# A change to a kernel

A Trainium2 kernel in Tile. Each change is traced through the code before it is run; then its result is given, and at the end why.

## The inputs

From the reference program:

~~~python
kernel_name = 'mk_decoder_postln_d2_seqx_r4_229e72'
~~~

The reference program's inputs, by name, type and shape:

~~~text
x: float32 [4, 512, 256]
ctx_1024: float32 [4, 1601, 256]
fside_1xSxS2_0: float32 [1, 512, 1601]
mask_BxS2_if1: int32 [4, 1601]
L0_attn_theta_K: float32 [256, 256]
L0_attn_theta_V: float32 [256, 256]
L0_attn_theta_Q: float32 [256, 256]
L0_attn_W0: float32 [256, 256]
L0_attn_b0: float32 [256]
L0_xattn_W1: float32 [256, 256]
L0_xattn_b1: float32 [256]
L0_xattn_W2: float32 [256, 256]
L0_xattn_b2: float32 [256]
L0_ffn_Wr: float32 [256, 8]
L0_ffn_br: float32 [8]
L0_ffn_Wi: float32 [8, 256, 1024]
L0_ffn_bi: float32 [8, 1024]
L0_ffn_Wg: float32 [8, 256, 1024]
L0_ffn_bg: float32 [8, 1024]
L0_ffn_Wo: float32 [8, 1024, 256]
L0_ffn_bo: float32 [8, 256]
L0_ffn_gamma: float32 [8, 256]
L0_ffn_beta: float32 [8, 256]
L1_attn_w_qkv: float32 [768, 256]
L1_attn_w_out: float32 [256, 256]
L1_xattn_Wq: float32 [256, 256]
L1_xattn_bq: float32 [256]
L1_xattn_Wk: float32 [256, 256]
L1_xattn_bk: float32 [256]
L1_xattn_Wv: float32 [256, 256]
L1_xattn_bv: float32 [256]
L1_xattn_Wo: float32 [256, 256]
L1_xattn_bo: float32 [256]
L1_ffn_ln_gamma: float32 [256]
L1_ffn_ln_beta: float32 [256]
L1_ffn_fc1_q: int32 [256, 1024]
L1_ffn_fc1_scales: float32 [2, 1024]
L1_ffn_fc1_bias: float32 [1024]
L1_ffn_fc2_q: int32 [1024, 256]
L1_ffn_fc2_scales: float32 [8, 256]
L1_ffn_fc2_bias: float32 [256]
~~~

## The kernel

This version passes the check below. Parts that the changes do not touch are left out, as marked.

~~~python
import math
from contextlib import ExitStack, contextmanager
import concourse.bass as bass
import concourse.tile as tile
from concourse import mybir
from concourse.masks import make_identity
from concourse._compat import with_exitstack
F32 = mybir.dt.float32
I32 = mybir.dt.int32
BF16 = mybir.dt.bfloat16
AF = mybir.ActivationFunctionType
ALU = mybir.AluOpType
AX = mybir.AxisListType
PSUM = bass.MemoryType.PSUM
P = 128
B, S, D = 4, 512, 256
S2 = 1601
NT = S // P
NKT = (S2 + P - 1) // P
KLAST = S2 - (NKT - 1) * P
E, FF = 8, 1024
NF = FF // P
NH, HD = 16, 16
# ... lines 24 to 29 left out
def kn_of(kt):
    return P if kt < NKT - 1 else KLAST
@with_exitstack
def decoder(ctx: ExitStack, tc: tile.TileContext, a: dict, out: bass.AP):
# ... lines 34 to 38 left out
    def psum_stage(n, pairs=3):
        with tc.tile_pool(name=f"psA{n}", bufs=pairs, space=PSUM) as pa:
            with tc.tile_pool(name=f"psB{n}", bufs=8 - 2 * pairs, space=PSUM) as pb:
# ... lines 42 to 45 left out
    def bank():
        return psum["B"].tile([P, 512], F32, tag="bank", name="bank")
# ... lines 48 to 59 left out
    def weight(pool, name):
        src = a[name]
        t = pool.tile([P, 2, src.shape[1]], F32, tag=name, name=name)
        nc.sync.dma_start(t, src.rearrange("(c p) n -> p c n", p=P))
        return t
# ... lines 65 to 88 left out
    def normalize(dst, r):
        mv = moments(r)
        rs = rstd_of(mv, eps5)
        for t in range(NT):
            nc.vector.tensor_scalar(
                dst[:, t, :], r[:, t, :], mv[:, t, 0:1], rs[:, t : t + 1], ALU.subtract, ALU.mult
# ... lines 95 to 145 left out
        ps = wide()
# ... lines 147 to 153 left out
    def to_xT(b):
        nc.scalar.copy(xT[b], transposed(x[b]))
    def mm(ps, terms):
        n = len(terms)
        for i, (l, r) in enumerate(terms):
            nc.tensor.matmul(ps, l, r, start=(i == 0), stop=(i == n - 1))
    ph2in = ExitStack()
    p2in = ph2in.enter_context(tc.tile_pool(name="p2in", bufs=1))
    with (
        psum_stage(2, 2),
        tc.tile_pool(name="p1w", bufs=1) as p1w,
        tc.tile_pool(name="p1", bufs=2) as p1,
        ExitStack() as ordered,
    ):
        thK = weight(p1w, "thKT")
        thQ = weight(p1w, "thQT")
        thV = weight(p1w, "thVT")
        thKr = weight(p1w, "thK")
        w0T = weight(p1w, "w0T")
# ... lines 173 to 176 left out
        ps = wide()
        for c in range(2):
            mm(ps[:, c, :D], [(thKr[:, e, c * P : (c + 1) * P], w0T[:, e, :]) for e in range(2)])
        nc.vector.tensor_tensor(merged, ps[:, :, :D], thV, ALU.subtract)
        b0b = p1w.tile([P, D], F32, tag="b0b", name="b0b")
        ps = bank()
        mm(ps[:, :D], [(ones, b0)])
        nc.vector.tensor_copy(b0b, ps[:, :D])
        w1 = weight(p2in, "w1")
        w2T = weight(p2in, "w2T")
        b1 = column(p2in, "b1")
        b2 = column(p2in, "b2")
        fs = p2in.tile([P, NT, S2], F32, tag="fs", name="fs")
        nc.sync.dma_start(fs, a["fside"].rearrange("o (t p) k -> p (o t) k", p=P))
        def load_ctxT(pool, b):
            t = pool.tile([P, 2, S2], F32, tag="ctxT", name="ctxT")
            nc.sync.dma_start(t, a["ctxT"][b].rearrange("(c p) k -> p c k", p=P))
            return t
        KHALF = (NKT + 1) // 2
        def load_ctx(b):
            ta = p2in.tile([P, KHALF, D], F32, tag="ctxa", name="ctxa")
            nc.sync.dma_start(ta, a["ctx"][b, : KHALF * P].rearrange("(t p) d -> p t d", p=P))
            tb = p2in.tile([P, NKT - KHALF, D], F32, tag="ctxb", name="ctxb")
            n = (NKT - 1) * P
            nc.sync.dma_start(
                tb[:, : NKT - 1 - KHALF, :],
                a["ctx"][b, KHALF * P : n].rearrange("(t p) d -> p t d", p=P),
            )
            nc.sync.dma_start(tb[:KLAST, NKT - 1 - KHALF, :], a["ctx"][b, n:])
            return [ta[:, k, :] for k in range(KHALF)] + [tb[:, k, :] for k in range(NKT - KHALF)]
        ctx_first = (load_ctxT(p2in, 0), load_ctx(0))
        ROWS = E * B * S
        xs = tc.dram_tile((ROWS, D), F32, name="xs")
# ... lines 210 to 217 left out
        def ttt(b):
# ... lines 219 to 221 left out
            for n, w in (("kT", thK), ("qT", thQ)):
                ps = wide()
                for o in range(2):
                    mm(ps[:, o, :], [(w[:, c, o * P : (o + 1) * P], xT[b][:, c, :]) for c in range(2)])
                t = p1.tile([P, 2, S], F32, tag=n, name=n)
                nc.scalar.copy(t, ps)
                kq.append(t)
# ... lines 229 to 233 left out
            for i in range(NT):
# ... lines 235 to 237 left out
                for w, t in enumerate((kT, qT)):
                    mm(ps[:, w, n], [(kT[:, c, blk], t[:, c, n]) for c in range(2)])
# ... lines 240 to 247 left out
            for l in range(1, NLEV):
                pt = bank()
# ... lines 250 to 252 left out
                nc.scalar.copy(back, pt.rearrange("p (j q) -> p j q", q=P))
                pa = bank()
                for j in range(NT):
                    mm(pa[:, j * P : (j + 1) * P], [(dg[:, j, :], inv[:, j, :])])
# ... lines 257 to 261 left out
                pc = bank()
                for j in range(NT):
                    mm(pc[:, j * P : (j + 1) * P], [(back[:, j, :], mid[:, j, :])])
# ... lines 265 to 269 left out
            def out_of(j):
                ps = bank()
                mm(
# ... lines 273 to 277 left out
            for j in range(NT):
                blk = slice(j * P, (j + 1) * P)
                ps = bank()
                mm(
# ... lines 282 to 289 left out
                ps = bank()
                mm(ps[:, :D], [(inv[:, j, :], rs[:, j, :])])
                nc.scalar.copy(z[:, j, :], ps[:, :D])
# ... lines 293 to 299 left out
        while going:
# ... lines 301 to 304 left out
            if waiting and len(going) < 2 and turn >= 7:
                going.append(ttt(waiting.pop(0)))
# ... lines 307 to 313 left out
    BLK = 2 * P
    NDYN = 2 * B * S // BLK - 1
    ys = tc.dram_tile(((E + NDYN) * BLK, D), F32, name="ys")
    def load_expert(e, names, pool):
        ts = []
        for name in names:
# ... lines 320 to 322 left out
            else:
                nc.gpsimd.indirect_dma_start(
                    t, None, a[name], bass.IndirectOffsetOnAxis(ap=e, axis=0)
                )
            ts.append(t)
# ... lines 328 to 331 left out
    wr = weight(prt, "Wr")
# ... lines 333 to 335 left out
    before = prt.tile([P, P], F32, tag="before", name="before")
# ... lines 337 to 373 left out
    def route(b):
        ps = bank()
        pl = ps[:, : NT * E].rearrange("p (t e) -> p t e", e=E)
        for t in range(NT):
            blk = slice(t * P, (t + 1) * P)
            mm(pl[:, t, :], [(xT[b][:, c, blk], wr[:, c, :]) for c in range(2)] + [(ones, br)])
# ... lines 380 to 413 left out
        ps = bank()
        pr = ps[:, : NT * E]
        mm(
# ... lines 417 to 426 left out
        for other, dst in ((pr.rearrange("p (t e) -> p t e", e=E), ranks), (i8, eks)):
# ... lines 428 to 430 left out
            nc.vector.tensor_reduce(
                dst[:, mine], own.rearrange("p k t e -> p (k t) e"), AX.X, ALU.add
            )
        rows = rsm.tile([P, 2 * NT], I32, tag="rows", name="rows")
        placed.append(rows)
        nc.vector.scalar_tensor_tensor(
            out=rows, in0=eks[:, mine], scalar=float(B * S), in1=ranks[:, mine], op0=ALU.mult, op1=ALU.add
        )
        picks.append(ws)
    placed = []
    def scatter(b, done=lambda inst: None):
        rows = placed[b]
        for t in range(NT):
            for k in range(2):
                done(
                    nc.gpsimd.indirect_dma_start(
                        xs, bass.IndirectOffsetOnAxis(ap=rows[:, k * NT + t : k * NT + t + 1], axis=0), x[b][:, t, :], None
                    )
                )
    def blocks_left():
        ps = bank()
        mm(ps[:, :E], [(full, carry)])
        n = prt.tile([P, E], F32, tag="n", name="n")
        nc.vector.tensor_copy(n, ps[:, :E])
        more = prt.tile([P, E, E - 1], F32, tag="more", name="more")
        nc.vector.tensor_tensor(
            more,
            n[:, :, None].to_broadcast([P, E, E - 1]),
            fields["more"][:, None, :].to_broadcast([P, E, E - 1]),
            ALU.is_gt,
        )
        nb = prt.tile([P, E], F32, tag="nb", name="nb")
        nc.vector.tensor_reduce(nb, more, AX.X, ALU.add)
        upto = prt.tile([P, E, E], F32, tag="upto", name="upto")
        nc.vector.tensor_tensor(
            upto,
            nb[:, None, :].to_broadcast([P, E, E]),
            fields["upto"].rearrange("p (e f) -> p e f", f=E),
            ALU.mult,
        )
        cum = prt.tile([P, E], F32, tag="cum", name="cum")
        nc.vector.tensor_reduce(cum, upto, AX.X, ALU.add)
        past = prt.tile([P, NDYN, E], F32, tag="past", name="past")
        nc.vector.tensor_tensor(
            past,
            cum[:, None, :].to_broadcast([P, NDYN, E]),
            fields["dyn"][:, :, None].to_broadcast([P, NDYN, E]),
            ALU.is_le,
        )
        ei = prt.tile([P, NDYN], F32, tag="ei", name="ei")
        nc.vector.tensor_reduce(ei, past, AX.X, ALU.add)
        nc.vector.tensor_tensor(past, past, nb[:, None, :].to_broadcast([P, NDYN, E]), ALU.mult)
        j = prt.tile([P, NDYN], F32, tag="j", name="j")
        nc.vector.tensor_reduce(j, past, AX.X, ALU.add)
        nc.vector.tensor_tensor(j, fields["dyn"], j, ALU.subtract)
        nc.vector.tensor_scalar(j, j, 1.0, float(E - 1), ALU.add, ALU.min)
        nc.vector.tensor_scalar(ei, ei, float(E - 1), None, ALU.min)
        wf = prt.tile([P, NDYN], F32, tag="wf", name="wf")
        nc.vector.tensor_scalar(wf, ei, float(P), fields["p"][:, 0:1], ALU.mult, ALU.add)
        xf = prt.tile([P, NDYN], F32, tag="xf", name="xf")
        nc.vector.tensor_scalar(xf, j, float(BLK), None, ALU.mult)
        nc.vector.scalar_tensor_tensor(
            out=xf, in0=ei, scalar=float(B * S), in1=xf, op0=ALU.mult, op1=ALU.add
        )
        wrow = prt.tile([P, NDYN], I32, tag="wrow", name="wrow")
        nc.vector.tensor_copy(wrow, wf)
        xrow = prt.tile([P, 2, NDYN], I32, tag="xrow", name="xrow")
        for h in range(2):
            nc.vector.tensor_scalar(xrow[:, h, :], xf, fields["p"][:, h : h + 1], None, ALU.add)
        nc.vector.tensor_tensor(cum, cum, nb, ALU.subtract)
        sc = prt.tile([P, NCH, E], F32, tag="sc", name="sc")
        nc.vector.tensor_tensor(sc, sels, cum[:, None, :].to_broadcast([P, NCH, E]), ALU.mult)
        yf = prt.tile([P, NCH], F32, tag="yf", name="yf")
        nc.vector.tensor_reduce(yf, sc, AX.X, ALU.add)
        nc.vector.tensor_tensor(yf, yf, eks, ALU.subtract)
        nc.vector.tensor_scalar(yf, yf, float(E - 1), float(BLK), ALU.add, ALU.mult)
        far = prt.tile([P, NCH], F32, tag="far", name="far")
        nc.vector.tensor_scalar(far, ranks, float(BLK), None, ALU.is_ge)
        nc.vector.tensor_tensor(yf, yf, far, ALU.mult)
        nc.vector.tensor_tensor(yf, yf, ranks, ALU.add)
        nc.vector.scalar_tensor_tensor(
# ... lines 512 to 517 stand in the diff
        gram = p2.tile([P, 2, D], F32, tag="gram", name="gram", bufs=1)
        side = p2.tile([P, 2], F32, tag="side", name="side", bufs=1)
        ps = wide()
        for o in range(2):
            mm(ps[:, o, :D], [(w2T[:, h, o * P : (o + 1) * P], w1[:, h, :]) for h in range(2)])
        nc.vector.tensor_copy(wT, ps[:, :, :D])
        ps = bank()
        for o in range(2):
            mm(ps[:, o : o + 1], [(w2T[:, h, o * P : (o + 1) * P], b1[:, h : h + 1]) for h in range(2)])
        nc.vector.tensor_tensor(b21, ps[:, :2], b2, ALU.add)
        ps = wide()
        for c in range(2):
            mm(ps[:, c, :D], [(wT[:, o, c * P : (c + 1) * P], wT[:, o, :]) for o in range(2)])
        nc.vector.tensor_copy(gram, ps[:, :, :D])
        ps = bank()
        for c in range(2):
            mm(ps[:, c : c + 1], [(wT[:, o, c * P : (c + 1) * P], b21[:, o : o + 1]) for o in range(2)])
        nc.vector.tensor_copy(side, ps[:, :2])
        QSCALE = 1.0 / math.sqrt(D)
        parts = ((0, 1024), (1024, S2 - 1024))
        steps = [(b, t) for b in range(B) for t in range(NT)]
        ctxTs, ctxns = {0: ctx_first[0]}, {0: ctx_first[1]}
        qs, scs, sums, pTs, rs_ = {}, {}, {}, {}, {}
        def more_columns(b):
            if b < B:
                ctxTs[b] = load_ctxT(p2 if b % 2 else p2in, b)
        def queries(b):
            q = p2.tile([P, 2, S], F32, tag="q", name="q", bufs=1)
            ps = wide()
            for o in range(2):
                mm(ps[:, o, :], [(gram[:, c, o * P : (o + 1) * P], xT[b][:, c, :]) for c in range(2)])
            for o in range(2):
                nc.vector.tensor_scalar(
                    q[:, o, :], ps[:, o, :], side[:, o : o + 1], QSCALE, ALU.add, ALU.mult
                )
            qs[b] = q
        def scored(b, t):
            blk = slice(t * P, (t + 1) * P)
            sc = p2.tile([P, S2], F32, tag="sc", name="sc")
            mx = small.tile([P, 2], F32, tag="mx", name="mx")
            for h, (k0, kw) in enumerate(parts):
                ps = wide()
                flat = ps.rearrange("p a n -> p (a n)")
                for s0 in range(0, kw, 512):
                    s1 = min(s0 + 512, kw)
                    mm(
                        flat[:, s0:s1],
                        [(qs[b][:, c, blk], ctxTs[b][:, c, k0 + s0 : k0 + s1]) for c in range(2)],
                    )
                nc.vector.tensor_tensor_reduce(
                    out=sc[:, k0 : k0 + kw],
                    in0=flat[:, :kw],
                    in1=fs[:, t, k0 : k0 + kw],
                    scale=1.0,
                    scalar=LOWEST,
                    op0=ALU.add,
                    op1=ALU.max,
                    accum_out=mx[:, h : h + 1],
                )
            nm = small.tile([P, 1], F32, tag="nm", name="nm")
            nc.vector.tensor_reduce(nm, mx, AX.X, ALU.max, negate=True)
            sm = small.tile([P, 1], F32, tag="sm", name="sm")
            nc.scalar.activation(sc, sc, AF.Exp, bias=nm, accum_out=sm)
            scs[b, t], sums[b, t] = sc, sm
        def turned(b, t):
            sc = scs.pop((b, t))
            pT = p2.tile([P, NKT, P], F32, tag="pT", name="pT")
            for k0 in (0, 8):
                ps = wide()
                flat = ps.rearrange("p a n -> p (a n)")
                for kt in range(k0, min(k0 + 8, NKT)):
                    kn = kn_of(kt)
                    nc.tensor.transpose(
                        flat[:kn, (kt - k0) * P : (kt - k0 + 1) * P], sc[:, kt * P : kt * P + kn], ident
                    )
                if k0 == 0:
                    nc.scalar.copy(pT[:, 0:8, :], flat.rearrange("p (k q) -> p k q", q=P))
                else:
                    n = NKT - 1 - k0
                    nc.vector.tensor_copy(
                        pT[:, k0 : NKT - 1, :], flat[:, : n * P].rearrange("p (k q) -> p k q", q=P)
                    )
                    nc.vector.tensor_copy(pT[:KLAST, NKT - 1, :], flat[:KLAST, n * P : (n + 1) * P])
            pTs[b, t] = pT
        def weighted(b, t):
            pT = pTs.pop((b, t))
            if t == 0:
                rs_[b] = p2.tile([P, NT, D], F32, tag="r", name="r", bufs=1)
            ps = bank()
            mm(ps[:, :D], [(pT[: kn_of(kt), kt, :], ctxns[b][kt][: kn_of(kt)]) for kt in range(NKT)])
            rs = small.tile([P, 1], F32, tag="rs", name="rs")
            nc.vector.reciprocal(rs, sums.pop((b, t)))
            nc.vector.scalar_tensor_tensor(
                out=rs_[b][:, t, :], in0=ps[:, :D], scalar=rs, in1=x[b][:, t, :], op0=ALU.mult, op1=ALU.add
            )
        def closing(b):
            r = rs_.pop(b)
            mv = moments(r)
            rs = rstd_ln(mv)
            yield
            for t in range(NT):
                nc.vector.tensor_scalar(
                    x[b][:, t, :], r[:, t, :], mv[:, t, 0:1], rs[:, t : t + 1], ALU.subtract, ALU.mult
                )
            for _ in range(2):
                yield
            to_xT(b)
            for _ in range(2):
                yield
            yield from route(b)
            if b < B - 1:
                scatter(b)
        ordered.enter_context(tc.manual_schedule())
        tc.keep_in_program_order(nc.scalar.preload_act_table_set(EXP_AND_LN))
        more_columns(1)
# ... lines 633 to 638 stand in the diff
        for i in range(len(steps) + 1):
            if i + 1 < len(steps):
                b, t = steps[i + 1]
                scored(b, t)
                if t == NT - 1:
                    more_columns(b + 2)
                    if b + 1 < B:
                        queries(b + 1)
            tail()
            if i < len(steps):
                turned(*steps[i])
            tail()
            if i > 0:
                b, t = steps[i - 1]
                weighted(b, t)
                if t == NT - 1:
                    if b + 1 < B:
# ... lines 656 to 663 stand in the diff
    ph2in.close()
# ... lines 665 to 671 stand in the diff
    liveb = p4a.tile([P, B, 2], F32, tag="liveb", name="liveb")
    bob = p4a.tile([P, D], F32, tag="bob", name="bob")
    def const(pool, name, shape, queue):
        t = pool.tile(shape, F32, tag=name, name=name)
        queue.dma_start(t, a[name])
        return t
    qd = [tc.dram_tile((NH * 32, S), F32, name=f"qd{b}") for b in range(B)]
    ksd = [tc.dram_tile((NH * 32, S), F32, name=f"ksd{b}") for b in range(B)]
    kcd = [tc.dram_tile((NH * 32, S2), F32, name=f"kcd{b}") for b in range(B)]
    def by_head(t):
        return t.rearrange("(h r) n -> h r n", r=32)
    def behind(t, rows):
        nc.scalar.dma_start(by_head(t)[:, HD:, :], a[rows].rearrange("(h r) n -> h r n", r=HD))
    def group_tiles(pool, name, n):
        return [
            pool.tile([P, n + 1], F32, tag=f"{name}{g}", name=f"{name}{g}")[:, :n] for g in range(NG)
        ]
    def values_tile(pool, name, n):
        t = pool.tile([P, n, NH * VW + HD - 1], F32, tag=name, name=name)
        nc.gpsimd.memset(t[:, :, NH * VW :], 0.0)
        heads = t[:, :, : NH * VW].rearrange("p k (h r) -> p k h r", r=VW)
        nc.gpsimd.memset(heads[:, :, :, HD : HD + 1], 1.0)
        return t
    with tc.tile_pool(name="p3", bufs=2) as p3, ExitStack() as ordered:
        W = {}
        for name in ("qkvQ", "qkvK", "xaQ", "xaK", "qkvV", "xaV", "outP", "xaO"):
            W[name] = weight(plw, name)
        bqc = column(plw, "bq")
        bkc = column(plw, "bk")
        bvc = column(plw, "bv")
        bo_x = row(plw, "xa_bo")
        def begin(i):
            e = i if i < E else wrow[:, i - E : i - E + 1]
            xb = p3.tile([P, 2, D], F32, tag="xb", name="xb", bufs=3)
            if i < E:
                nc.sync.dma_start(
                    xb, xs[i * B * S : i * B * S + BLK, :].rearrange("(h p) d -> p h d", p=P)
                )
            else:
                for h in range(2):
                    nc.gpsimd.indirect_dma_start(
                        xb[:, h, :],
                        None,
                        xs,
                        bass.IndirectOffsetOnAxis(ap=xrow[:, h, i - E : i - E + 1], axis=0),
                    )
            wi, wg = expert_first[i] if i < 2 else load_expert(e, expert_in, pmw)
            return i, e, wi, wg, xb
        def turned(i, e, wi, wg, xb):
            ps = bank()
            pv = ps.rearrange("p (c n) -> p c n", c=2)
            for c in range(2):
                for h in range(2):
                    nc.tensor.transpose(
                        pv[:, c, h * P : (h + 1) * P], xb[:, h, c * P : (c + 1) * P], ident
                    )
            xbT = p3.tile([P, 2, BLK], F32, tag="xbT", name="xbT")
            nc.vector.tensor_copy(xbT, pv)
            return i, e, wi, wg, xb, xbT
        def first_half(i, e, wi, wg, xb, xbT):
            (wo,) = load_expert(e, ("eWo",), p3)
            g = p3.tile([P, NF, BLK], F32, tag="g", name="g")
            for w, func in ((wi, AF.Gelu), (wg, AF.Sigmoid)):
                for f0 in range(0, NF, 4):
                    ps = wide()
                    pv = ps.rearrange("p a (h n) -> p (a h) n", n=BLK)
                    dst = g[:, f0 : f0 + 4, :]
                    if w is wg:
                        dst = p3.tile([P, 4, BLK], F32, tag="sg", name="sg")
                    for k in range(4):
                        f = f0 + k
                        mm(
                            pv[:, k, :],
                            [
                                (w[:, c * FF + f * P : c * FF + (f + 1) * P], xbT[:, c, :])
                                for c in range(2)
                            ],
                        )
                    for k in range(4):
                        bias = w[:, 2 * FF + f0 + k : 2 * FF + f0 + k + 1]
                        nc.scalar.activation(dst[:, k, :], pv[:, k, :], func, bias=bias)
                    if w is wg:
                        part = g[:, f0 : f0 + 4, :]
                        nc.vector.tensor_tensor(part, part, dst, ALU.mult)
# ... lines 756 to 758 left out
        def second_half(i, wo, xb, g):
            ps = bank()
            pv = ps.rearrange("p (h d) -> p h d", d=D)
            for h in range(2):
                blk = slice(h * P, (h + 1) * P)
                mm(pv[:, h, :], [(g[:, f, blk], wo[:, f * D : (f + 1) * D]) for f in range(NF)])
# ... lines 765 to 778 left out
        def attention_first():
            ready["diagq"] = const(p4a, "c_diagq", [P, 896], nc.scalar)
            later = p3.tile([P, 2 * P], F32, tag="c_later", name="c_later", bufs=1)
            nc.scalar.dma_start(later, a["c_later"])
            ready["later"] = p4a.tile([P, 2 * P], BF16, tag="later", name="later")
            yield
            nc.gpsimd.tensor_copy(ready["later"], later)
# ... lines 786 to 788 left out
            for i, k0 in enumerate(range(0, S2, 512)):
                kw = min(512, S2 - k0)
                for h in range(2):
                    nc.scalar.dma_start(at[2 * i + h][:, :kw], a["ctxT"][0, h * P : (h + 1) * P, k0 : k0 + kw])
            yield
            for i, k0 in enumerate(range(0, S2, 512)):
                kw = min(512, S2 - k0)
# ... lines 796 to 799 left out
                for t, name in zip(pair, ("c_cos", "c_sin")):
                    nc.scalar.dma_start(t, a[name][:, k0 : k0 + kw])
# ... lines 802 to 811 left out
            for i in range(2 * NT):
                t = p4a.tile([P, 4, 32], F32, tag=f"ng{i}", name=f"ng{i}")
                nc.gpsimd.memset(t, 0.0)
                ngs.append(t)
# ... lines 816 to 818 left out
            ready["vals"] = [values_tile(p4a, "v0", NKT)]
            yield
            any_ = p3.tile([4 * B, 4], F32, tag="any", name="any", bufs=1)
            for c, k0 in enumerate(range(0, S2, 401)):
                kw = min(401, S2 - k0)
                mi = p3.tile([4 * B, 401], I32, tag="mi", name="mi", bufs=1)[:, :kw]
                for b in range(B):
                    nc.sync.dma_start(
                        mi[4 * b : 4 * b + 4, :], a["mask"][b, k0 : k0 + kw].partition_broadcast(4)
# ... lines 828 to 830 left out
                nc.sync.dma_start(mrow[:, k0 : k0 + kw], mf)
                nc.vector.tensor_reduce(any_[:, c : c + 1], mf, AX.X, ALU.max)
                yield
            for b in range(B):
                nc.scalar.dma_start(
                    by_head(kcd[b])[:, HD + 4, :], mrow[4 * b].partition_broadcast(NH)
# ... lines 837 to 846 left out
            ps = bank()
            mm(ps[:, : 4 * B], [(ones16, dia)])
# ... lines 849 to 852 left out
            ps = bank()
            mm(ps[0:1, :D], [(bvc[:, c : c + 1], W["xaO"][:, c, :]) for c in range(2)])
            nc.vector.tensor_tensor(bo_x, bo_x, ps[0:1, :D], ALU.add)
            yield
            ps = bank()
            mm(ps[:, :D], [(ones, bo_x)])
# ... lines 859 to 862 left out
        read = [begin(0), begin(1)]
# ... lines 864 to 866 left out
        for i in range(1, n):
            if i + 1 < n:
                read.append(begin(i + 1))
# ... lines 870 to 881 left out
    with ExitStack() as s4:
# ... lines 883 to 889 left out
        chunks = [(k, min(512, S2 - k)) for k in range(0, S2, 512)]
        NBIG = S2 // 512
        TAIL = S2 - NBIG * 512
# ... lines 893 to 897 left out
        diagq, later_, qt, kself, ngs, vself, vals = (
            ready[k] for k in ("diagq", "later", "qt", "ks", "ngs", "vself", "vals")
        )
        kcross = group_tiles(p4c, "kc", S2)
        def to_rows(dram, c, k0, kw, src):
            nc.sync.dma_start(by_head(dram)[8 * c : 8 * c + 8, :HD, k0 : k0 + kw], src)
# ... lines 904 to 906 left out
        index = {u: i for i, u in enumerate(units)}
# ... lines 908 to 913 left out
        def combined(b):
            ws = picks[b]
            def gather(y, t, k):
                i = (2 * b + k) * NT + t
                nc.gpsimd.indirect_dma_start(
                    y, None, ys, bass.IndirectOffsetOnAxis(ap=yrows[:, i : i + 1], axis=0)
# ... lines 920 to 940 left out
            def turned(c):
# ... lines 942 to 946 left out
                nc.scalar.copy(xT[b][:, c, :], ps)
# ... lines 948 to 953 left out
        def self_rows(b, c):
            def item(name, dram, scale):
                ps = one()
                mm(ps, [(W[name][:, i, c * P : (c + 1) * P], xT[b][:, i, :]) for i in range(2)])
# ... lines 958 to 965 left out
        def self_values(b):
            def item(k):
                ps = one()[:, :D]
                mm(ps, [(xT[b][:, c, k * P : (k + 1) * P], W["qkvV"][:, c, :]) for c in range(2)])
                dst = vself[b % 2][:, k, : NH * VW].rearrange("p (h r) -> p h r", r=VW)
                nc.scalar.copy(dst[:, :, :HD], ps.rearrange("p (h r) -> p h r", r=HD))
# ... lines 972 to 987 left out
        def chunk(n):
            while len(chunk_tiles) < min(n + 2, len(stream)):
                b, c = stream[len(chunk_tiles)]
                k0, kw = chunks[c]
                t = p4.tile([P, 2, 512], F32, tag="cx", name="cx", bufs=2)
                nc.sync.dma_start(
                    t[:, :, :kw], a["ctxT"][b].rearrange("(c p) k -> p c k", p=P)[:, :, k0 : k0 + kw]
                )
                chunk_tiles.append(t)
            return [chunk_tiles[n][:, h, :] for h in range(2)]
        def context(b, keys, values, here=None):
            def key(src, i, c, eng):
                flush(1)
                k0, kw = chunks[i]
                ps = one()
                mm(ps[:, :kw], [(W["xaK"][:, h, c * P : (c + 1) * P], src()[h][:, :kw]) for h in range(2)])
                raw = raw_tile()
                nc.scalar.activation(raw[:, :kw], ps[:, :kw], AF.Identity, bias=bkc[:, c : c + 1])
                rotated(raw, kw, slice(k0, k0 + kw), eng, ready["turn", i] if here else None)
                going.append(lambda: to_rows(kcd[b], c, k0, kw, raw[:, :kw]))
            def value(src, k):
                kn, c0 = kn_of(k), (k % 4) * P
                ps = one()[:, :D]
                mm(ps[:kn], [(src()[c][:, c0 : c0 + kn], W["xaV"][:, c, :]) for c in range(2)])
                dst = vals[b % 2][:kn, k, : NH * VW].rearrange("p (h r) -> p h r", r=VW)
                nc.scalar.copy(dst[:, :, :HD], ps[:kn].rearrange("p (h r) -> p h r", r=HD))
            items = []
            for i in sorted({*keys, *values}):
                if here is None:
                    src = lambda n=len(stream): chunk(n)
                    stream.append((b, i))
                else:
                    src = lambda i=i: here[2 * i : 2 * i + 2]
                eng = nc.gpsimd if here is None else nc.vector
                if i in keys:
                    items += [lambda s=src, i=i, c=c: key(s, i, c, eng) for c in range(2)]
                if i in values:
                    items += [lambda s=src, k=k: value(s, k) for k in range(4 * i, min(4 * i + 4, NKT))]
            return items
        def cross_queries(b, c):
            def item():
                ps = one()
                mm(ps, [(W["xaQ"][:, h, c * P : (c + 1) * P], xT[b][:, h, :]) for h in range(2)])
# ... lines 1031 to 1035 left out
                going.append(lambda: to_rows(qd[b], c, 0, S, raw))
# ... lines 1037 to 1043 left out
        def slot1(u, s):
            b, g, cross = u
            heads = (2, 3) if s % 2 == 0 else (0, 1)
# ... lines 1047 to 1051 left out
            tiles = [
                (j, slice(j * 32, j * 32 + 32), ps1.tile([P, 512], F32, tag="one", name="one"))
                for j in heads
            ]
            if cross and i == 0:
                for t in range(NT):
                    for j, rows, ps in tiles:
                        mm(
# ... lines 1060 to 1072 left out
            for j, rows, ps in tiles:
                mm(ps, [(qt[g][rows, t * P : (t + 1) * P], kt[rows, c * 512 : (c + 1) * 512])])
            def reduce():
# ... lines 1076 to 1089 left out
                if s % 2 == 1 and c == (NBIG - 1 if cross else 0):
                    nc.vector.tensor_reduce(
                        ngs[(index[u] % 2) * NT + t][:, :, HD],
# ... lines 1093 to 1098 left out
        def subtracted(u):
            pt = one()
            for t in range(NT):
                ng = ngs[(index[u] % 2) * NT + t]
# ... lines 1103 to 1108 left out
        def scores(u, k, half, h):
            b, g, cross = u
            kn = kn_of(k) if cross else P
# ... lines 1112 to 1114 left out
            nc.tensor.matmul(
                ps[:kn], kt[rows, k * P : k * P + kn], q2[rows, :], start=True, stop=cross
            )
            return ps
        def exponents(u, k, half, pair):
            kn = kn_of(k) if u[2] else P
# ... lines 1121 to 1126 left out
            for h, ps in enumerate(pair):
                nc.scalar.activation(ex[:kn, h, :], ps[:kn], AF.Exp)
            state["ex", u, k, half] = ex
        def weighted(u, k, q0=0, q1=S):
            b, g, cross = u
            kn = kn_of(k) if cross else P
            n = NKT if cross else NT
            if k == 0 and q0 == 0:
                state["po"] = psv.tile([P, 512], F32, tag="po", name="po")
            for j in range(4):
                ex = state["ex", u, k, j // 2]
                c0 = (4 * g + j) * VW
                nc.tensor.matmul(
                    state["po"][j * 32 : j * 32 + 32, q0:q1],
                    (vals if cross else vself)[b % 2][:kn, k, c0 : c0 + 32],
                    ex[:kn, j % 2, q0:q1],
# ... lines 1143 to 1147 left out
        def finish(u):
            b, g, cross = u
            ot = p4.tile([P, S], F32, tag="ot", name="ot", bufs=1)
            nc.scalar.copy(ot, state["po"])
# ... lines 1152 to 1154 left out
            def divided():
# ... lines 1156 to 1160 left out
                nc.vector.reciprocal(rd, pv[:, :, :, HD])
                nc.vector.tensor_tensor(
                    at[:, :, g * 64 : (g + 1) * 64].rearrange("p t (j r) -> p t j r", r=HD),
                    pv[:, :, :, :HD],
                    rd[:, :, :, None].to_broadcast([P, NT, 4, HD]),
                    ALU.mult,
                )
            into = extras[index[u] + 1]
# ... lines 1169 to 1171 left out
            def turned(c):
# ... lines 1173 to 1179 left out
                nc.scalar.copy(state["atT"][:, c, :], pt)
            def projected(t):
                ps = one()[:, :D]
                wo = W["xaO" if cross else "outP"]
                mm(ps, [(state["atT"][:, c, t * P : (t + 1) * P], wo[:, c, :]) for c in range(2)])
# ... lines 1185 to 1190 left out
                if t == NT - 1:
                    quiet[index[u] + 1] += ends
            def forward(c):
# ... lines 1194 to 1198 left out
                nc.scalar.copy(xT[b][:, c, :], ps)
# ... lines 1200 to 1207 left out
            if not cross:
                extras[index[u] + 2].insert(0, lambda: forward(0))
                extras[index[u] + 2].insert(1, lambda: forward(1))
        gl, bl, b1f = (column(p4c, n) for n in ("ln_gamma", "ln_beta", "fc1_bias"))
        f1, f2 = [None] * 4, [None] * 4
        def dequantized(i):
            first, m = i < 4, i % 4
            def load():
                q = p4.tile([P, S + 1], I32, tag="raw", name="raw", bufs=4)[:, :S]
                sc = p4.tile([P, S + 1], F32, tag="swp", name="swp")[:, :S]
                if first:
# ... lines 1219 to 1230 left out
            def multiply():
                if first:
                    f1[m] = p4a.tile([P, S + 1], F32, tag=f"ks{m}", name=f"f1{m}")[:, :S]
                    dst = f1[m]
                else:
                    if m % 2 == 0:
                        t = p4a.tile([P, NT, NH * VW + HD - 1], F32, tag=f"vs{m // 2}", name=f"f2{m}")
                        t = t.rearrange("p k r -> p (k r)")
                        f2[m], f2[m + 1] = t[:, :512], t[:, 512:1024]
                    dst = f2[m]
                q, sc = state.pop(("fc", i))
                nc.vector.scalar_tensor_tensor(
                    out=dst, in0=q, scalar=-128.0, in1=sc, op0=ALU.add, op1=ALU.mult
# ... lines 1244 to 1271 left out
        def block(b):
            hidden = []
            def chunk_of(f):
                if not hidden:
                    if b % 2 == 0:
                        for g in range(3):
                            t = p4c.tile([P, S2 + 1], F32, tag=f"kc{g}", name=f"h{g}")
# ... lines 1279 to 1284 left out
            def first(f):
# ... lines 1286 to 1288 left out
                mm(ps, [(w[c][:, cols], xT[b][:, c, :]) for c in range(2)])
                nc.scalar.activation(chunk_of(f), ps, AF.Silu, bias=b1f[:, f : f + 1])
            def second(t):
                ps = spare()[:, :D]
                mm(
                    ps,
                    [
                        (chunk_of(f)[:, t * P : (t + 1) * P], f2[f // 2][:, (f % 2) * D : (f % 2 + 1) * D])
                        for f in range(NF)
                    ],
                )
                nc.vector.scalar_tensor_tensor(
                    out=x[b][:, t, :], in0=ps, scalar=0.5, in1=x[b][:, t, :], op0=ALU.mult, op1=ALU.add
                )
                if t % 2 == 0:
                    return
                xp = x[b][:, t - 1 : t + 1, :]
                mv = moments(xp, 2)
                rs = rstd_newton(mv, 2)
                for h in range(2):
                    nc.vector.tensor_scalar(
                        xp[:, h, :], xp[:, h, :], mv[:, h, 0:1], rs[:, h : h + 1], ALU.subtract, ALU.mult
                    )
                nc.sync.dma_start(
                    out[b].rearrange("(t p) d -> p t d", p=P)[:, t - 1 : t + 1, :], xp
                )
            return [lambda f=f: first(f) for f in range(NF)], [lambda t=t: second(t) for t in range(NT)]
        order1 = [(u, s) for u in units for s in range(slots1(u))]
        ends1, n = {}, 0
        for u in units:
            n += slots1(u)
            ends1[u] = n
        done = {"n": 0}
        def next1():
            n = done["n"]
            for u in units:
                if n == ends1[u] + 2:
                    if ("q2", u) not in state:
                        subtracted(u)
            if n >= len(order1):
                done["n"] += 1
                return lambda: None
            done["n"] += 1
            return slot1(*order1[n])
        for b in range(1, B):
            i = index[b - 1, 0, False]
            summed, normal, turn = combined(b)
            if b == 1:
                first_sums = summed
            else:
                quiet[i - 2] += summed
            quiet[i] += normal
            for c in range(2):
                items, rows = self_rows(b, c)
                extras[i + 1 + 2 * c] += (turn if c == 0 else []) + items
                starts[i + 2 + 2 * c].append(rows)
            extras[i + 2] += self_values(b)
        for b in range(B):
            i = index[b - 1, 0, True] if b else index[B - 1, 0, False]
            for c in range(2):
                items, rows = cross_queries(b, c)
                extras[i + (1 if b else 0) + 2 * c] += items
                starts[i + 2 + 2 * c].append(rows)
            for g in range(NG):
                starts[i + 1 + g].append(lambda b=b, g=g: from_rows(kcross, kcd[b], g))
        tc.keep_in_program_order(nc.scalar.preload_act_table_set(EXP_AND_LN))
        fetch, add, turn = combined(0)
        values1 = context(1, (), range(4))
        keys1 = context(1, range(4), ())
        chunk(0)
        vals.append(values_tile(p4c, "v1", NKT))
        for f in fetch:
            f()
        for f in first_sums:
            f()
        cosT = const(p4c, "c_cos", [P, S2], nc.sync)
        sinT = const(p4c, "c_sin", [P, S2], nc.sync)
        for f in context(0, (), range(4), here=qt + kself):
            f()
        keys0 = context(0, range(4), (), here=qt + kself)
        (k0_, q0_), rows0 = self_rows(0, 0)
        (k1_, q1_), rows1 = self_rows(0, 1)
        for f in keys0[0:2] + keys0[4:6] + values1[:6] + add + values1[6:] + turn:
            f()
        for f in (k0_, q0_, rows0, *keys0[2:4], *keys0[6:8], *self_values(0), k1_, q1_, rows1):
            f()
# ... lines 1375 to 1385 stand in the diff
                extras[index[b, g, True]] += work[:n]
                work = work[n:]
        nothing = lambda: None
        quiet[index[1, 0, True]].append(bias_out)
        for b in range(B - 1):
            i = index[b, NG - 1, True] + 2
            steps, turn = block_input(b)
            quiet[i] += steps[:-1]
            extras[i + 1] += turn
            quiet[i + 2].append(steps[-1])
        loads, products = zip(*(dequantized(i) for i in range(8)))
        work = [loads[0], loads[1], nothing, nothing]
        for i in range(8):
            work += [products[i], loads[i + 2] if i < 6 else nothing, nothing]
        quiet[index[3, 2, True]] += work
        for i, u in enumerate(units):
            for f in starts[i]:
                f()
            nk = NKT if u[2] else NT
            work = extras[i]
            ran = 0
            alone.append(u)
            while done["n"] < ends1[u] + LEAD:
                reduces = [next1() for _ in range(min(2, ends1[u] + LEAD - done["n"]))]
                for f in reduces:
                    f()
                if ran < len(work) - nk // 2:
                    work[ran]()
                    ran += 1
            alone.clear()
            del work[:ran]
            ran = 0
            for k in range(nk):
                behind = (u, k - 1)
                if k == 0:
                    behind = (units[i - 1], (NKT if units[i - 1][2] else NT) - 1) if i else None
                filled = ran < len(work) and ran * nk < (k + 1) * len(work)
                if u == units[-1]:
                    pairs = [[scores(u, k, half, h) for h in range(2)] for half in range(2)]
                    for half in range(2):
                        next1()
                        exponents(u, k, half, pairs[half])
                        if quiet[i]:
                            quiet[i].pop(0)()
                    weighted(*behind)
                for half in range(2 if u != units[-1] else 0):
                    first = scores(u, k, half, 0)
                    reduce = next1()
                    exponents(u, k, half, (first, scores(u, k, half, 1)))
                    reduce()
                    if quiet[i]:
                        quiet[i].pop(0)()
                    if behind is None:
                        pass
                    elif not filled:
                        weighted(*behind, half * 256, half * 256 + 256)
                    elif half == 0:
                        weighted(*behind)
                while filled and ran < len(work) and ran * nk < (k + 1) * len(work):
                    work[ran]()
                    ran += 1
            while ran < len(work):
                work[ran]()
                ran += 1
            while quiet[i]:
                quiet[i].pop(0)()
        weighted(units[-1], NKT - 1)
        def ending():
            for work in (extras[len(units)], quiet[len(units)]):
                while work:
                    work.pop(0)()
                    yield
            steps, turn = block_input(B - 1, rstd_newton)
            for f in steps[:-1] + turn + steps[-1:]:
                f()
                yield
        firsts, seconds = zip(*(block(b) for b in range(B)))
        rest = ending()
        for work in (firsts[0], firsts[1], seconds[0], firsts[2], seconds[1], firsts[3], seconds[2], seconds[3]):
            if work is firsts[3]:
                for _ in rest:
                    pass
            for f in work:
                f()
                next(rest, None)
# ... lines 1471 to 1485 left out
def _constants():
# ... lines 1487 to 1494 left out
    lev.append(s <= t)
# ... lines 1496 to 1512 left out
    kc = np.zeros((4, 16, S2), f)
# ... lines 1514 to 1521 left out
    inv = (f(1.0) / np.power(f(10000.0), np.arange(0, HD, 2, dtype=f) / f(HD))).astype(f)
    fr = (np.arange(S2, dtype=f)[:, None] * inv[None, :]).astype(f)
    em = np.concatenate([fr, fr], 1).T
    sgn = np.where(np.arange(HD) % 2 == 0, -1.0, 1.0)[:, None].astype(f)
# ... lines 1526 to 1528 left out
def _arrange(v):
    qkv = v["L1_attn_w_qkv"]
    o = {
# ... lines 1532 to 1557 left out
        "xaV": v["L1_xattn_Wv"].T,
# ... lines 1559 to 1590 left out
~~~

## The check

Each version is built for the chip and then run in the instruction-level simulator with its race detector on. The run must end, and the outputs must be finite and agree with the reference within bounds. A version can fail by a data race, a semaphore race, a deadlock, NaN or inf, wrong values, a read of memory that it has not written, or a refusal by the build. The simulator fills memory that was never written with NaN and refuses most reads of bytes that still belong to an earlier tile. Tile gives a tile its slot at its first write; tiles of one tag take their slots in the order in which the code first writes them, while other ready work may be reordered; a deadlock over slots is found when the kernel is built.

## Change 1, to the kernel above

~~~diff
--- before.py
+++ after.py
@@ -512,6 +512,9 @@
             out=yrows, in0=eks, scalar=float(BLK), in1=yf, op0=ALU.mult, op1=ALU.add
         )
         return wrow, xrow
+    VW = HD + 1
+    VROW = NH * VW + HD - 1
+    vd = {b: tc.dram_tile((P, NKT * VROW), F32, name=f"vd{b}") for b in (2, 3)}
     with tc.tile_pool(name="p2", bufs=2) as p2, ExitStack() as ordered:
         wT = p2.tile([P, 2, D], F32, tag="wT", name="wT", bufs=1)
         b21 = p2.tile([P, 2], F32, tag="b21", name="b21", bufs=1)
@@ -633,6 +636,36 @@
         queries(0)
         scored(*steps[0])
         tails = []
+        xaV = weight(p2, "xaV")
+        values, places = [], {}
+        def value(b, k):
+            if not places:
+                big = p2in.tile([P, NT * S2], F32, tag="fs", name="v23")
+                rest = p2in.tile([P, KHALF * D], F32, tag="ctxa", name="v2")
+                for i in range(NKT):
+                    places[3, i] = big[:, i * VROW : (i + 1) * VROW]
+                    j = NKT + i
+                    places[2, i] = (
+                        big[:, j * VROW : (j + 1) * VROW] if i < 9 else rest[:, (i - 9) * VROW : (i - 8) * VROW]
+                    )
+                for t in (big[:, : 22 * VROW], rest[:, : 4 * VROW]):
+                    t = t.rearrange("p (k r) -> p k r", r=VROW)
+                    nc.gpsimd.memset(t[:, :, NH * VW :], 0.0)
+                    heads = t[:, :, : NH * VW].rearrange("p k (h r) -> p k h r", r=VW)
+                    nc.gpsimd.memset(heads[:, :, :, HD : HD + 1], 1.0)
+            kn = kn_of(k)
+            ps = bank()[:, :D]
+            mm(ps[:kn], [(ctxTs[b][:, c, k * P : k * P + kn], xaV[:, c, :]) for c in range(2)])
+            dst = places[b, k][:kn, : NH * VW].rearrange("p (h r) -> p h r", r=VW)
+            nc.scalar.copy(dst[:, :, :HD], ps[:kn].rearrange("p (h r) -> p h r", r=HD))
+            if b == 2 and k == NKT - 1:
+                nc.sync.dma_start(vd[2][:, : 9 * VROW], big_of(2, 0, 9))
+                nc.sync.dma_start(vd[2][:, 9 * VROW :], big_of(2, 9, NKT))
+            if b == 3 and k == NKT - 1:
+                nc.sync.dma_start(vd[3], big_of(3, 0, NKT))
+        def big_of(b, k0, k1):
+            first = places[b, k0]
+            return bass.AP(first.tensor, first.offset, [first.ap[0], [1, (k1 - k0) * VROW]])
         def tail():
             if tails and next(tails[0], tails) is tails:
                 tails.pop(0)
@@ -656,8 +689,14 @@
                         ctxns[b + 1] = load_ctx(b + 1)
                     tails.append(closing(b))
             tail()
+        values = [lambda b=b, k=k: value(b, k) for b in (2, 3) for k in range(NKT)]
         while tails:
             tail()
+            for f in values[:2]:
+                f()
+            values = values[2:]
+        for f in values:
+            f()
         ordered.close()
         scatter(B - 1, lambda inst: unordered("xs", inst))
         wrow, xrow = blocks_left()
@@ -665,7 +704,6 @@
     late_w, late_a = ExitStack(), ExitStack()
     plw = late_a.enter_context(tc.tile_pool(name="plw", bufs=1))
     QS = 1.0 / math.sqrt(HD)
-    VW = HD + 1
     p4a = late_a.enter_context(tc.tile_pool(name="p4a", bufs=1))
     mrow = tc.dram_tile((4 * B, S2), F32, name="mrow")
     live = p4a.tile([P, 4 * B], F32, tag="live", name="live")
@@ -1375,11 +1413,11 @@
         flush(0)
         for i, (n0, n1) in enumerate(((0, 4), (4, 6), (6, 7), (7, 8))):
             extras[i] = keys1[n0:n1] + extras[i]
-        later = [
-            context(2, range(4), ()) + context(3, range(2), ()),
-            context(3, range(2, 4), ()) + context(2, (), range(4)),
-            context(3, (), range(4)),
-        ]
+        later = [context(2, range(4), ()), context(3, range(4), ())]
+        for b in (2, 3):
+            starts[index[b - 1, 1, True]].append(
+                lambda b=b: nc.sync.dma_start(vals[b % 2].rearrange("p k r -> p (k r)"), vd[b])
+            )
         for b, work in enumerate(later):
             for g in range(NG):
                 n = -(-len(work) // (NG - g))
~~~

### Trace

1. Hunks in order.
 - Hunk 1: `VW`, `VROW` and two DRAM tiles `vd[2]`, `vd[3]` of (P, NKT * VROW) are defined ahead of p2.
 - Hunk 2: `xaV` is loaded into p2. `value(b, k)` allocates new tiles on p2in tags `fs` and `ctxa`, memsets parts of them, runs matmuls into a `bank`, copies on ScalarE, and DMAs into `vd`. `big_of` hand-builds an AP.
 - Hunk 3: 26 `value` calls run in and after the tail loop.
 - Hunk 4: the old `VW` line goes.
 - Hunk 5: `context(2/3, (), range(4))` goes; two DMAs `vals[b % 2]` <- `vd[b]` are added to `starts`.

2. Constants. S2 = 1601, so NKT = 13 and KLAST = 1601 - 1536 = 65. NH * VW = 16 * 17 = 272 and VROW = 272 + 15 = 287. KHALF = 7. A `vd` row is 13 * 287 = 3731 floats. `values_tile` makes [P, 13, 287], and "p k r -> p (k r)" also gives 3731, so the reload shapes agree.

3. Does the packing stay inside the tiles? `big` has 4 * 1601 = 6404 floats. Batch 3 takes blocks 0..12; batch 2, i = 0..8, takes blocks 13..21, ending at 22 * 287 = 6314. `rest` has 7 * 256 = 1792 floats; batch 2, i = 9..12, takes blocks 0..3, ending at 1148. Both fit, and no two blocks overlap.

4. Are the old tiles of tags `fs` and `ctxa` finished with? `fs` is last read in `scored(3, 3)`, at i = 14. Batch 3's `ctxa` is last read in `weighted(3, 3)`, at i = 16. The first `value` comes after that loop, so both earlier tiles have had their last readers by then, and Tile orders the new memsets behind those reads. The slot sizes match: 6404 floats against [P, 4, 1601], and 1792 against [P, 7, 256].

5. Are `ctxTs[2]` and `ctxTs[3]` still alive? Batch 2 is loaded in p2in after batch 0, and batch 3 in p2 after batch 1; `more_columns(4)` and beyond load nothing. Both are the last tiles of their tags, so the matmuls read the right columns, k*128 .. k*128 + kn, with the last slice ending at 1536 + 65 = 1601.

6. PSUM and engines. `bank()` comes from psB, whose count is 8 - 2*2 = 4. Each value tile uses 256 of 512 columns as one accumulation group with `start` on its first matmul. ScalarE reads PSUM and writes fp32 to SBUF. GpSimd touches only SBUF. All of these are legal, and the copy function needs no table switch, since the Trainium skill says cheap functions such as copy sit in every set.

7. `big_of`: the AP is [partition step, 128] and [1, (k1 - k0) * 287], starting at the block. For (2, 0, 9) it covers blocks 13..21 of `big`; for (2, 9, 13) blocks 0..3 of `rest`; for (3, 0, 13) blocks 0..12 of `big`. Each stays inside its tensor's row. The name is defined after `value` but before any call. `first.ap[0]` comes from `places[b, k0]`, which is not cut to `kn`, so all 128 partitions are read.

8. Which bytes do those DMAs find written? For a full block (k = 0, say): ScalarE writes columns 0..15 of each head on 128 partitions, the second memset writes column 16 of each head, and the first writes 272..286. All 287 columns on all partitions are covered. Middle trip k = 8: the same. So the DMA `vd[2][:, : 9 * VROW]` reads only written bytes.

9. Last trip, b = 2, k = 12: `kn = kn_of(12)` is 65. `dst = places[b, k][:kn, ...]` restricts the copy to partitions 0..64. On partitions 65..127 only the memsets write: column HD of each head and the tail. Columns 0..15 of all 16 heads there, 256 floats per partition, get no write under the tile `v2`. Is there another writer? The memsets name only `NH * VW :` and `HD : HD + 1`; nothing else in the hunk writes `rest`. The block lies at 861..1147 of the slot, where batch 3's `ctxa` had put rows of `ctx`.

10. The read follows at once: `nc.sync.dma_start(vd[2][:, 9 * VROW :], big_of(2, 9, NKT))` takes all 128 partitions, so it reads those 63 partitions' head columns. They still belong to the earlier `ctxa` tile. The removed path never met this: `value` in `context` writes `[:kn]`, and `weighted` reads `[:kn, k, ...]` with kn = 65. The DMA is the first reader that is not cut to KLAST.

11. The same occurs for b = 3: block 12 of `big`, floats 3444..3730, partitions 65..127, bytes last held by `fs`, read by `nc.sync.dma_start(vd[3], big_of(3, 0, NKT))`.

12. Reload: `vals[b % 2]` is a tracked tile, so its overwrite waits on earlier matmul readers; `vd` is a Tile DRAM tile, so the reload is ordered after the stores. The unit order is left out, so whether the reload's place in program order follows batch b-2's last `weighted` is not shown. In numbers, the stale rows would never reach a matmul, as `:kn` cuts them.

13. Space: `xaV` is 2 * 256 * 4 = 2 KiB, doubled by bufs=2 to 4 KiB in p2. Several pools are left out, so no total can be formed; this stays a small open chance of a refusal.

14. Weighing: the packing, lifetimes, PSUM and engine rules close. The second store of batch 2 reads head columns of partitions 65..127 that the new tile never wrote and that still hold `ctxa`, on every schedule. It comes before the batch 3 store and far before the reload. The forecast is a refused stale read at that DMA.

Verdict before the run: it reads memory that it has not written, or goes out of bounds (chance of passing: 6 in 100).

### Result

The version read memory that it had not written, or went out of bounds.

~~~text
RuntimeError: Attempt to read data for sbuf tensor v2_2661 (id: 332) accessed memory that's potentially conflicting with
  - ctxa_2353 (line 197, id: 288)
~~~

## Trying a fix

Step 10 found this: the message's `v2_2661` is `rest`, read by batch 2's second store over bytes still held by `ctxa_2353`. Step 11 gives the same slip in `v23`. One memset of the head columns, inside the loop over both tiles, supplies the missing writes.

~~~diff
--- before.py
+++ after.py
@@ -653,4 +653,5 @@
                     nc.gpsimd.memset(t[:, :, NH * VW :], 0.0)
                     heads = t[:, :, : NH * VW].rearrange("p k (h r) -> p k h r", r=VW)
+                    nc.gpsimd.memset(heads[:, :, :, :HD], 0.0)
                     nc.gpsimd.memset(heads[:, :, :, HD : HD + 1], 1.0)
             kn = kn_of(k)
~~~

The three memsets now cover all 287 columns of every packed block on 128 partitions, so both block 12 stores read only bytes of their own tiles. The ScalarE copies overwrite those zeros and must wait for them, an order Tile derives. No space or PSUM tile is added. The remaining risk is a later fault hidden so far, in the hand-built access pattern at the close of `p2in` or in the reload of `vals`; it weighs less than the closed fault. Chance of passing: 82 in 100.

The patched version passed the check.

The run confirms that no byte stored to `vd` is left unwritten; the patched version was not run on a chip. The patch cures the fault in both tiles, though it zeroes the head columns of all 26 blocks where two had the gap, so every ScalarE copy follows a memset that it overwrites. Cutting block 12's stores, and its reloads, to `KLAST` partitions was another place. Batch 3's half was not tested alone.

## Why change 1 failed

The deciding rule is the check's: most reads of bytes that still belong to an earlier tile are refused, this DMA's among them. Before the change, the printed writer and reader of values were both cut to `:kn`, which protected these lines.

By the printed code, only the checker objects: the stale floats go to `vd` and back to `vals`, but `weighted` passes no partition past `kn` to a matmul. The added zeros give the stores defined bytes to read and change no value that reaches a matmul. The failing version on a chip is not run.

The trace in hindsight. The forecast was right, and steps 9 and 10 decided it. Step 6 is unsupported on one count: it took four psB banks from `psum_stage(2, 2)`, but that `with` block ends before `BLK = 2 * P`, and the stage open around p2 is in lines left out. The outcome does not rest on that number.

Step 11 named a second fault, in batch 3's last block. No run reached it; the added memset stands in the loop over both tiles and covers that block too, so the patched version lacks it.

Step 12 rested on the left-out unit order and step 13 on left-out pools. The patch alters neither the reloads nor `xaV`, and the patched version passed, so in the simulator both doubts are closed: the kernel fits and the reload order holds.

To carry over. When a new reader takes more of a tile than the earlier readers did, such as a DMA over all partitions where the last block is filled only in part, check that every byte it reads is written under that tile, or cut the reader to the bytes that are. This matters above all when the tile reuses an older tile's slot.
